# A change to a kernel

A Trainium2 kernel in raw Bass. Each change is traced through the code before it is run; then its result is given, and at the end why.

## The inputs

From the reference program:

~~~python
kernel_name = 'mk_xattn_seq_d2_seqx_r4_a7b5fe'
~~~

The reference program's inputs, by name, type and shape:

~~~text
x: float32 [16, 128, 512]
ctx_2048: float32 [16, 128, 512]
mask_1x1xSxS2_fc1: float32 [1, 1, 128, 128]
mask_Bx1xSxS2_ff1: float32 [16, 1, 128, 128]
mask_BxS2_bf1: bool [16, 128]
L0_xattn_ln1_s: float32 [512]
L0_xattn_ln1_b: float32 [512]
L0_xattn_w_qkv: float32 [512, 1536]
L0_xattn_b_qkv: float32 [1536]
L0_xattn_w_ao: float32 [512, 512]
L0_xattn_b_ao: float32 [512]
L0_xattn_ln2_s: float32 [512]
L0_xattn_ln2_b: float32 [512]
L0_xattn_w_q: float32 [512, 512]
L0_xattn_b_q: float32 [512]
L0_xattn_w_kv: float32 [512, 1024]
L0_xattn_b_kv: float32 [1024]
L0_xattn_w_co: float32 [512, 512]
L0_xattn_b_co: float32 [512]
L0_xattn_ln3_s: float32 [512]
L0_xattn_ln3_b: float32 [512]
L0_xattn_w1: float32 [512, 2048]
L0_xattn_b1: float32 [2048]
L0_xattn_w2: float32 [2048, 512]
L0_xattn_b2: float32 [512]
L1_xattn_Wq: float32 [512, 512]
L1_xattn_Wk: float32 [512, 512]
L1_xattn_Wv: float32 [512, 512]
L1_xattn_Wo: float32 [512, 512]
L1_xattn_ln_gamma: float32 [512]
L1_xattn_ln_beta: float32 [512]
L1_xattn_gate: float32 [1]
~~~

## The kernel

This version passes the check below. Parts that the changes do not touch are left out, as marked.

~~~python
from contextlib import ExitStack
import concourse.bass as bass
from concourse import mybir
NB, T, H = 16, 128, 512
NH, HD = 16, 32
KC = H // 128
GB = 2
GT = GB * T
NG = NB // GB
FF = 4 * H
NPAIR = FF // 256
SLOTS = 8
STG = 4
EPS = 1e-5
SCALE = float(HD) ** -0.5
GELU_A, GELU_C = 0.044715, 0.7978845608028654
UNITS = {"A": dict(q=0, k=1, v=2, o=3), "B": dict(q=4, k=5, v=6, o=7), "D": dict(k=16, v=17, q=18, o=19)}
W1_UNIT = [8, 10, 12, 14]
W2_UNIT = [9, 11, 13, 15]
COL = dict(ln1_s=0, ln1_b=4, ln2_s=8, ln2_b=12, ln3_s=16, ln3_b=20, lna_s=24, lna_b=28,
           A_q=32, A_k=36, B_q=40, B_k=44, b1=48)
NCOL = 48 + FF // 128
ROW = dict(A_v=0, A_o=1, B_v=2, B_o=3, C_o=4)
ROW_SLOT = dict(A_v=0, A_o=1, B_v=0, B_o=2, C_o=1)
class Mark:
    def __init__(self, counter, value):
        self.counter, self.value = counter, value
class Counter:
    def __init__(self, sem, strides):
        self.sem, self.n, self.strides = sem, 0, strides
class Marks:
    def __init__(self, nc, ctx):
        self.nc, self.ctx = nc, ctx
        self.counters, self.made = [], []
        self.loop = None
        self.waited = {}
    def counter(self, name, attention=0, hidden=0):
        c = Counter(self.ctx.enter_context(self.nc.semaphore(name)), dict(attention=attention, hidden=hidden))
        c.name = name
        self.counters.append(c)
        return c
    def now(self, *counters):
        return [Mark(c, c.n) for c in counters]
    def up(self, instruction, counter, by=1):
        instruction.then_inc(counter.sem, by)
        counter.n += by
        mark = Mark(counter, counter.n)
        if self.loop:
            self.made.append(mark)
        return mark
    def wait(self, engine, *marks):
        for mark in marks:
            if mark is None:
                continue
            c = mark.counter
            key = (engine.engine, c.name)
            if self.waited.get(key, 0) >= mark.value:
                continue
            self.waited[key] = mark.value
            value = mark.value
            if self.loop and c.strides[self.loop[1]]:
                self.moving.add(c.name)
                assert mark.value > 0, c.name
                value = self.loop[0] * c.strides[self.loop[1]] + value
            engine.wait_ge(c.sem, value)
    def run(self, kind, turns, body):
        before = {c.name: c.n for c in self.counters}
        with self.nc.Fori(0, turns) as i:
            self.loop, self.waited, self.made, self.moving = (i, kind), {}, [], set()
            body(i)
        for c in self.counters:
            grown = c.n - before[c.name]
            assert grown == c.strides[kind] or (grown == 0 and c.name not in self.moving), (c.name, kind, grown)
            c.n += grown * (turns - 1)
            for mark in self.made:
                if mark.counter is c:
                    mark.value += grown * (turns - 1)
        self.loop, self.waited, self.made = None, {}, []
def build(nc, x, enc, mask_a, mask_b, mask_d, weights, columns, rows, gate, ident_in, out):
    f32, f32r, u8 = mybir.dt.float32, mybir.dt.float32r, mybir.dt.uint8
    ALU, ACT, AX = mybir.AluOpType, mybir.ActivationFunctionType, mybir.AxisListType
    pe, dve, act, pool, sp = nc.tensor, nc.vector, nc.scalar, nc.gpsimd, nc.sync
    ctx = ExitStack()
    with ctx:
        def sb(name, shape, dt=f32):
            return ctx.enter_context(nc.sbuf_tensor(name, shape, dt))
        whi = sb("weights_hi", [128, SLOTS, KC, H], f32r)
        wlo = sb("weights_lo", [128, SLOTS, KC, H], f32r)
        raw = sb("weights_raw", [128, STG, H])
# ... lines 90 to 93 left out
        qT = sb("qT", [128, 2, KC, GT])
        kT = sb("kT", [128, 2, KC, GT])
        vv = sb("v", [128, 2, GB, H])
        prob = sb("prob", [128, 2, NH * T])
        probT = sb("probT", [128, 2, 512])
        lnx = sb("ln_tile", [128, 2, H])
        res = sb("residual", [128, 2, H])
        msk = sb("mask", [128, 2, T])
        mbias = sb("mask_bias", [128, 2, T])
        mrow = sb("mask_rows", [128, 2, T], u8)
        cols = sb("columns", [128, NCOL])
        brow = sb("bias_rows", [128, 3, H])
        ident = sb("identity", [128, 128])
# ... lines 107 to 113 left out
        gatec = sb("gate", [128, 2])
        ps = ctx.enter_context(nc.psum_tensor("psum", [128, 8, 512], f32))
        S_BANK = 0
        T_BANK = 4
        U_BANK = 6
        xs = [x] + [nc.dram_tensor(f"stream{n}", (NB * T, H), f32, kind="Internal").ap() for n in (1, 2, 3)] + [out]
        m = Marks(nc, ctx)
        up, wait = m.up, m.wait
        c_const = m.counter("constants_loaded")
        c_power = m.counter("minus_half_set")
        c_small = m.counter("constants_made")
        c_raw = [m.counter(f"raw{k}_loaded", attention=16) for k in range(STG)]
        c_whi = m.counter("w_hi", attention=4)
        c_wlo = m.counter("w_lo", attention=4)
        c_wld = m.counter("w_lo_by_dve")
        c_lnx = [m.counter(f"ln_tile{t}_loaded", attention=32, hidden=32) for t in range(2)]
        c_rawx = [m.counter(f"raw_tile{t}_loaded", attention=32) for t in range(2)]
# ... lines 131 to 164 left out
        c_x = m.counter("stream_updated", attention=4, hidden=4)
# ... lines 166 to 174 left out
        for c, by in [(c, 1) for c in (c_pv, c_o, c_tr, c_scores, c_exp, c_rt, c_x, c_clo, c_pta, c_ptd)] + [(c, 16) for c in c_store]:
            sp.sem_inc(c.sem, by)
            c.n += by
        bank_free = [[] for _ in range(8)]
        at = {}
        def get(key):
            return at.get(key)
        for dst, src in ((ident[:, :], ident_in), (cols[:, :], columns), (gatec[:, 0:1], gate.to_broadcast([128, 1])),
                         (msk[:, 0, :], mask_a)):
            const = up(sp.dma_start(dst, src), c_const, 16)
        def load_bias_row(name):
            return up(sp.dma_start(brow[:, ROW_SLOT[name], :], rows[ROW[name]:ROW[name] + 1, :].to_broadcast([128, H])), c_const, 16)
        pool.memset(power[:, :], -0.5).then_inc(c_power.sem, 1)
        pool.wait_ge(c_power.sem, 1)
        for name in ("A_v", "A_o", "B_o"):
            const = load_bias_row(name)
        def fixed(engine):
            if m.loop:
                engine.nop(nofuse=True)
        def load_tile(t, src, row, counter):
            wait(sp, get(("lnx free", t)))
            at["lnx", t] = up(sp.dma_start(lnx[:, t, :], src[bass.ds(row, T), :]), counter[t], 16)
        def load_weight(unit, chunk, buf):
            wait(sp, get(("raw free", buf)))
            at["raw", buf] = up(sp.dma_start(raw[:, buf, :], weights[unit, chunk, :, :]) if isinstance(unit, int)
                                else sp.dma_start(raw[:, buf, :], weights[bass.ds(unit, 1), chunk, :, :].rearrange("a p n -> (a p) n")),
                                c_raw[buf], 16)
        def split_weight(slot, chunk, buf, by=pool, counter=None):
            if isinstance(slot, int):
                dst_hi, dst_lo = whi[:, slot, chunk, :], wlo[:, slot, chunk, :]
            else:
                dst_hi, dst_lo = (w[:, bass.ds(slot, 1), chunk, :].rearrange("p a n -> p (a n)") for w in (whi, wlo))
            free = None if m.loop else get(("slot free", slot))
            wait(act, at["raw", buf], free)
            hi = up(act.activation(dst_hi, raw[:, buf, :], ACT.Copy), c_whi)
            wait(by, hi, at["raw", buf])
            at["w"] = at["w", slot if isinstance(slot, int) else "loop"] = at["raw free", buf] = up(
                by.tensor_tensor(dst_lo, raw[:, buf, :], dst_hi.bitcast(f32), ALU.subtract), counter or c_wlo)
        def statistics():
            for t in range(GB):
                wait(dve, at["lnx", t], get("xhat"))
                a = up(dve.bn_stats(stats[:, t, :], lnx[:, t, :]), c_stat)
            for t in range(GB):
                wait(dve, a)
                fixed(dve)
                b = up(dve.bn_aggr(mv[:, t, :], stats[:, t, :]), c_stat)
            wait(pool, b)
            fixed(pool)
            c = up(pool.tensor_scalar(rstd[:, :], mv[:, :, 1], EPS, None, ALU.add), c_rstd)
            wait(pool, c)
            at["rstd"] = up(pool.tensor_tensor(rstd[:, :], rstd[:, :], power[:, :], ALU.pow), c_rstd)
        def normalise():
            for t in range(GB):
                wait(dve, at["rstd"])
                at["xhat"] = at["tile", t] = up(dve.tensor_scalar(
                    lnx[:, t, :], lnx[:, t, :], mv[:, t, 0:1], rstd[:, t:t + 1], ALU.subtract, ALU.mult), c_xhat)
        def fill_transpose(t, ln):
            wait(pe, at["tile", t] if ln else at["lnx", t], *bank_free[T_BANK + t])
            for c in range(KC):
                last = pe.transpose(ps[:, T_BANK + t, 128 * c:128 * c + 128], lnx[:, t, 128 * c:128 * c + 128], ident[:, :])
            at["ft", t] = up(last, c_ft if ln else c_fr)
        def fill_split(t, ln, buf, ln_name):
            hi, lo = (v[:, buf, :, T * t:T * t + T] for v in (xhi, xlo))
            src = ps[:, T_BANK + t, :].rearrange("p (c n) -> p c n", c=KC)
            free = at.get(("inputs free", buf))
            if ln:
                y = lnx[:, t, :].rearrange("p (c n) -> p c n", c=KC)
                g0, b0 = COL[ln_name + "_s"], COL[ln_name + "_b"]
                wait(act, at["ft", t])
                for c in range(KC):
                    last = act.activation(y[:, c, :], src[:, c, :], ACT.Identity, bias=cols[:, b0 + c:b0 + c + 1],
                                          scale=cols[:, g0 + c:g0 + c + 1])
                done = up(last, c_y)
                bank_free[T_BANK + t] = [done]
                wait(dve, done, free)
                a = up(dve.tensor_copy(hi, y), c_fhi)
                wait(pool, a, free)
                b = up(pool.tensor_tensor(lo, y, hi.bitcast(f32), ALU.subtract), c_flo)
                at["lnx free", t] = b
            else:
                at["lnx free", t] = at["ft", t]
                wait(act, at["ft", t], free)
                a = up(act.activation(hi, src, ACT.Copy), c_rhi)
                wait(dve, a, free)
                b = up(dve.tensor_tensor(lo, src, hi.bitcast(f32), ALU.subtract), c_rlo)
                bank_free[T_BANK + t] = [b]
            at["inputs", buf, t] = b
            at["inputs hi", buf, t] = a
        def project(phase, name, half, g_par, buf, bank, parts=(0, 1)):
            slot = UNITS[phase][name] % SLOTS
            if 0 in parts:
                wait(pe, *[at["inputs", buf, t] for t in (range(GB) if name != "v" else [half])], *bank_free[bank])
            for part in parts:
                if name == "v":
                    tok = slice(T * half, T * half + T)
                    todo = [(c, ps[:, bank, :], a[:, buf, c, tok], w[:, slot, c, :], 3 * c + n)
                            for c in range(2 * part, 2 * part + 2) for n, (a, w) in enumerate(((xhi, whi), (xhi, wlo), (xlo, whi)))]
                else:
                    o = slice(128 * (2 * half + part), 128 * (2 * half + part) + 128)
                    todo = [(c, ps[:, bank, GT * part:GT * part + GT], w[:, slot, c, o], a[:, buf, c, :], 3 * c + n)
                            for c in range(KC) for n, (w, a) in enumerate(((whi, xhi), (whi, xlo), (wlo, xhi)))]
                for c, dst, stationary, moving, n in todo:
                    last = pe.matmul(dst, stationary, moving, start=n == 0, stop=n == 3 * KC - 1)
            if 1 not in parts:
                return
            done = up(last, c_u)
            at["inputs free", buf] = at["slot free", slot] = done
            if name == "v":
                old = get(("v free", g_par))
                if phase == "D":
                    wait(act, done, old)
                    e = up(act.activation(vv[:, g_par, half, :], ps[:, bank, :], ACT.Copy), c_uv)
                else:
                    wait(dve, done, old)
                    e = up(dve.tensor_tensor(vv[:, g_par, half, :], ps[:, bank, :], brow[:, ROW_SLOT[phase + "_v"], :], ALU.add), c_ud)
            else:
                dst = (qT if name == "q" else kT)[:, g_par, 2 * half:2 * half + 2, :]
                wait(act, done, get(("qk free", g_par)))
                if phase == "D":
                    e = up(act.activation(dst, ps[:, bank, :].rearrange("p (c n) -> p c n", c=2), ACT.Copy), c_ua)
                else:
                    col = COL[f"{phase}_{name}"] + 2 * half
                    for k in range(2):
                        last = act.activation(dst[:, k, :], ps[:, bank, GT * k:GT * k + GT], ACT.Identity,
                                              bias=cols[:, col + k:col + k + 1])
                    e = up(last, c_ua)
            at[name, g_par] = e
            bank_free[bank] = [e]
        def unit_list(phase):
            if phase == "A":
                return [("q", 0, None), ("q", 1, None), ("k", 0, None), ("k", 1, None), ("v", 0, None), ("v", 1, None)]
            return [("k", 0, 0), ("k", 1, 0), ("v", 0, 0), ("v", 1, 0), ("q", 0, 1), ("q", 1, 1)]
        def mask_bias(phase, b, par):
            if phase == "B":
                wait(dve, at["mask", par], get(("mask bias free", par)))
                at["mask bias", par] = up(dve.tensor_scalar(mbias[:, par, :], msk[:, par, :], 1.0, 10000.0, ALU.subtract, ALU.mult), c_mb)
            if phase == "D":
                row = mrow[:, par, :]
                wait(dve, at["mask", par], get(("mask bias free", par)))
                a = at["mask free", par] = up(dve.tensor_scalar(mbias[:, par, :], row, 1.0, 3e38, ALU.subtract, ALU.mult), c_mb)
                wait(dve, a)
                at["mask bias", par] = up(dve.tensor_scalar(mbias[:, par, :], mbias[:, par, :], 4.0, None, ALU.mult), c_mb2)
        def period(phase, b, k, prev, cur=True, units=None, fills=(), weight=None, extra=()):
            par, gp, half = k % 2, (k // 2) % 2, k % 2
            pp = 1 - par
            pgp, phalf = ((k - 1) // 2) % 2, (k - 1) % 2
            P, Pp = prob[:, par, :], prob[:, pp, :]
            heads = lambda v: v.rearrange("p (h n) -> p h n", n=T)
            if prev:
                pph, pb = prev
                wait(sp, get(("stored", pp)))
                at["res", pp] = up(sp.dma_start(res[:, pp, :], xs["ABCD".index(pph)][bass.ds(pb * T, T), :]), c_res[pp], 16)
            for t in range(GB if fills else 0):
                src, row, ln_name, buf = fills
                load_tile(t, src, row + t * T, c_lnx if ln_name else c_rawx)
            if weight:
                load_weight(weight[0], weight[2], k % STG)
            if cur:
                wait(pe, at["q", gp], at["k", gp], at["v", gp], *(f for j in range(4) for f in bank_free[j]))
                for c in range(KC):
                    for j in range(4):
                        r, tk = slice(32 * j, 32 * j + 32), slice(T * half, T * half + T)
                        last = pe.matmul(ps[:, S_BANK + j, T * c:T * c + T], qT[r, gp, c, tk], kT[r, gp, c, tk], start=True, stop=True)
                scores = up(last, c_scores)
# ... lines 339 to 342 left out
                for h in range(2):
                    s = slice(1024 * h, 1024 * h + 1024)
                    wait(dve, scores, at["mask bias", par if phase != "A" else 0], get(("prob free", par)), const)
                    other = (msk[:, par if phase == "B" else 0, :] if phase != "D" else mbias[:, par, :])
                    at["masked", h] = up(dve.scalar_tensor_tensor(
# ... lines 348 to 354 left out
                if phase != "D":
                    for h in range(2):
                        s = slice(1024 * h, 1024 * h + 1024)
                        wait(pool, at["masked", h], at["mask bias", par if phase == "B" else 0])
                        mb = mbias[:, par if phase == "B" else 0, :]
                        at["masked", h] = up(pool.tensor_tensor(heads(P[:, s]), heads(P[:, s]),
# ... lines 361 to 364 left out
            def row_max(h):
                wait(dve, at["masked", h], get(("max free", par)))
                at["max", h] = up(dve.tensor_reduce(negmax[:, par, 8 * h:8 * h + 8], heads(P[:, 1024 * h:1024 * h + 1024]),
                                                    AX.X, ALU.max, negate=True), c_max)
            def exps(q):
                wait(act, at["max", q // 2], at["masked", q // 2], get(("total free", par)))
                for s in range(4 * q, 4 * q + 4):
                    last = act.activation(P[:, T * s:T * s + T], P[:, T * s:T * s + T], ACT.Exp,
                                          bias=negmax[:, par, s:s + 1], accum_out=total[:, par, s:s + 1])
                at["exp"] = up(last, c_exp)
            def unit(n, bank, parts=(0, 1)):
                if units:
                    uph, lst, ugp = units
                    name, hf, buf = lst[n]
                    project(uph, name, hf, ugp, ugp if buf is None else buf, bank, parts)
            def transpose_prob(c):
                bank = T_BANK + c % 2
                wait(pe, at["prob", pp], *bank_free[bank])
                for j in range(4):
                    last = pe.transpose(ps[:, bank, T * j:T * j + T], Pp[:, T * (4 * j + c):T * (4 * j + c) + T], ident[:, :])
# ... lines 385 to 387 left out
                if c % 2 == 0:
                    wait(act, done, get(("probT free", 0)))
                    e = up(act.activation(probT[:, 0, :], ps[:, bank, :], ACT.Copy), c_pta)
                else:
                    wait(dve, done, get(("probT free", 1)))
                    e = up(dve.tensor_copy(probT[:, 1, :], ps[:, bank, :]), c_ptd)
                bank_free[bank] = [e]
                at["probT", c % 2] = e
            def times_v(c):
                wait(pe, at["probT", c % 2], *(bank_free[0] if c == 0 else []))
                for j in range(4):
                    o = (4 * c + j) * HD
                    last = pe.matmul(ps[32 * j:32 * j + 32, 0, T * c:T * c + T], vv[:, pgp, phalf, o:o + HD],
                                     probT[:, c % 2, T * j:T * j + T], start=True, stop=True)
                at["pv"] = at["probT free", c % 2] = up(last, c_pv)
                if c == KC - 1 and phalf == 1:
                    at["v free", pgp] = at["pv"]
            def context_split():
                wait(act, at["pv"], get("ctx free"))
                a = up(act.activation(chi[:, 0, :], ps[:, 0, :], ACT.Copy), c_chi)
                wait(dve, a, get("ctx free"))
                at["ctx"] = up(dve.tensor_tensor(clo[:, 0, :], ps[:, 0, :], chi[:, 0, :].bitcast(f32), ALU.subtract), c_clo)
                bank_free[0] = [at["ctx"]]
# ... lines 411 to 414 left out
            if prev:
                transpose_prob(0)
                transpose_prob(1)
            if cur:
                row_max(0)
                exps(0)
            unit(1, U_BANK + 1)
            if cur:
                row_max(1)
            if prev:
                times_v(0)
                times_v(1)
                transpose_prob(2)
                transpose_prob(3)
            if normal:
                normalise()
            if cur:
                exps(1)
            unit(2, U_BANK, parts=(0,))
            if prev:
                times_v(2)
                times_v(3)
                context_split()
            unit(2, U_BANK, parts=(1,))
            if cur:
                exps(2)
            for t in range(GB if fills else 0):
                fill_transpose(t, normal)
                fill_split(t, normal, fills[3], fills[2])
            if cur:
                exps(3)
            if prev:
                slot = UNITS[pph]["o"] % SLOTS
                if pph != "D":
                    wait(pool, at["res", pp], const)
                    resb = up(pool.tensor_tensor(res[:, pp, :], res[:, pp, :], brow[:, ROW_SLOT[pph + "_o"], :], ALU.add), c_resb)
                wait(pe, at["ctx"], *bank_free[U_BANK + 1])
                n = 0
                for c in range(KC):
# ... lines 454 to 458 left out
                if pph != "D":
                    wait(dve, done, resb)
                    e = up(dve.tensor_tensor(res[:, pp, :], ps[:, U_BANK + 1, :], res[:, pp, :], ALU.add), c_x)
                else:
                    wait(dve, done, at["res", pp])
                    e = up(dve.scalar_tensor_tensor(res[:, pp, :], ps[:, U_BANK + 1, :], gatec[:, 1:2], res[:, pp, :],
                                                    ALU.mult, ALU.add), c_x)
                bank_free[U_BANK + 1] = [e]
                wait(sp, e)
                at["stored", pp] = up(sp.dma_start(xs["ABCD".index(pph) + 1][bass.ds(pb * T, T), :], res[:, pp, :]), c_store[pp], 16)
            if cur:
# ... lines 470 to 474 left out
                for h in range(2):
                    s = slice(1024 * h, 1024 * h + 1024)
                    rb = rtotal[:, par, 8 * h:8 * h + 8].unsqueeze(2).to_broadcast([128, 8, T])
                    at["prob", par] = up(dve.tensor_tensor(heads(P[:, s]), heads(P[:, s]), rb, ALU.mult), c_prob)
            if weight:
                split_weight(weight[1], weight[2], k % STG)
            for f in extra:
                f()
        def load_mask(phase, b, k):
            p, row = (k + 1) % 2, bass.ds((b + 1) * T, T)
            wait(sp, get(("mask free", p)))
            if phase == "B":
                ins = sp.dma_start(msk[:, p, :], mask_b[row, :])
            else:
                ins = sp.dma_start(mrow[:, p, :], mask_d[:, row].to_broadcast([128, T]))
            at["mask", p] = up(ins, c_mload[p], 16)
        def weight_now(units, chunks=range(KC)):
            todo = [(u, c) for u in units for c in chunks]
            for n, (u, c) in enumerate(todo):
                load_weight(u, c, n % STG)
                split_weight(u % SLOTS, c, n % STG)
        def attention(phase, first_prev, last_units, kv, q, next_kv, weights_from, weights_after, last_fills):
            lst = unit_list(phase)
            def step(b, k, i=None):
                odd = k % 2
                gp_next = (k // 2 + 1) % 2
                fills = ()
                if odd:
                    buf = (k // 2) % 2 if phase == "A" else 0
                    fills = (kv[0], (b - 1 + 2 * GB) * T, kv[1], buf)
                elif phase != "A":
                    fills = (q[0], (b + GB) * T, q[1], 1)
                weight = None
                if weights_from is not None:
                    u = b // 4 if i is None else i + (k == 0)
                    weight = (u + weights_from, u + weights_from % SLOTS, k)
                return dict(units=(phase, lst[3 * odd:3 * odd + 3], gp_next), fills=fills, weight=weight)
            if first_prev is None:
                pv, o, tr, sc, ex, rt = m.now(c_pv, c_o, c_tr, c_scores, c_exp, c_rt)
                at.update({("probT free", 0): pv, ("probT free", 1): pv, "ctx free": o, ("prob free", 1): tr,
                           ("v free", 1): pv, ("qk free", 1): sc, ("max free", 1): ex, ("total free", 1): rt})
                at["stored", 0], at["stored", 1] = m.now(*c_store)
                finished = {U_BANK + 1: m.now(c_x), 0: m.now(c_clo), T_BANK: m.now(c_pta), T_BANK + 1: m.now(c_ptd)}
            if phase == "B":
                at["mask free", 1], at["mask bias free", 1] = m.now(c_masked, c_biased)
            if phase == "D":
                at["mask bias free", 1], = m.now(c_masked)
                at["mask free", 1], = m.now(c_mb)
                load_mask("D", -1, 3)
            period(phase, 0, 0, first_prev, **step(0, 0))
            if first_prev is None:
                for bank, marks in finished.items():
                    bank_free[bank] = bank_free[bank] + marks
            if weights_from is not None:
                for slot in range(weights_from % SLOTS, weights_from % SLOTS + 4):
                    wait(act, get(("slot free", slot)))
                    wait(pool, get(("slot free", slot)))
            def body(i):
                for k in (1, 2, 3, 4):
                    b = i * 4 + k
                    period(phase, b, k % 4, (phase, i * 4 + (k - 1)), **step(b, k % 4, i))
            m.run("attention", 3, body)
            kw = step(13, 1)
            kw["fills"] = next_kv
            period(phase, 13, 1, (phase, 12), **kw)
            if phase == "A":
                wait(sp, *m.now(c_ud))
                b_v = load_bias_row("B_v")
                wait(dve, b_v)
            for b in (14, 15):
                kw = step(b, b % 4)
                kw["units"], kw["fills"] = None, last_fills[b - 14]
                if last_units:
                    wait(pe, at["w"])
                    kw["units"] = (last_units, unit_list(last_units)[3 * (b - 14):3 * (b - 14) + 3], 0)
                if weights_after:
                    kw["extra"] = [lambda u=weights_after[b - 14]: weight_now([u])]
                period(phase, b, b % 4, (phase, b - 1), **kw)
            wait(pe, at["w"])
        hx = lambda n: prob[:, 0, 512 * (n % 4):512 * (n % 4) + 512]
        hw = lambda n: prob[:, 1, 512 * (n % 4):512 * (n % 4) + 512]
        def pair(g, gp, jp, cur=True, ahead=1, last=2):
            bank = U_BANK + jp % 2
            if cur:
                slot = W1_UNIT[jp // 2] % SLOTS
                wait(pe, at["inputs", gp, 0], at["inputs", gp, 1], *bank_free[bank], None if m.loop else get(("w", slot)))
                for e in range(2):
                    o = slice(128 * (2 * (jp % 2) + e), 128 * (2 * (jp % 2) + e) + 128)
                    n = 0
                    for c in range(KC):
                        for w, a in ((whi, xhi), (whi, xlo), (wlo, xhi)):
                            mm = pe.matmul(ps[:, bank, GT * e:GT * e + GT], w[:, slot, c, o], a[:, gp, c, :],
                                           start=n == 0, stop=n == 3 * KC - 1)
                            n += 1
                h = at["slot free", slot] = at["inputs free", gp] = up(mm, c_h)
            if ahead:
                q = (jp - 1) % 4
                wait(act, at["tanh in", q])
                th = up(act.activation(hw(q), hw(q), ACT.Tanh, scale=GELU_A * GELU_C), c_th)
            if cur:
                wait(act, h, get(("hx free", jp % 4)))
                for e in range(2):
                    col = COL["b1"] + 2 * jp + e
                    ins = act.activation(hx(jp)[:, GT * e:GT * e + GT], ps[:, bank, GT * e:GT * e + GT], ACT.Identity,
                                         bias=cols[:, col:col + 1])
                x_ = up(ins, c_hx)
                bank_free[bank] = [x_]
                wait(act, x_, get(("hw free", jp % 4)))
                sq = up(act.activation(hw(jp), hx(jp), ACT.Square), c_sq)
            if ahead:
                wait(dve, th, at["hx", q])
                y = up(dve.scalar_tensor_tensor(hw(q), hw(q), 1.0, hx(q), ALU.add, ALU.mult), c_gy)
                at["hx free", q] = y
                gb = (jp - 1) % 2
                wait(dve, y, get(("gelu free", gb)))
                ghi = up(dve.tensor_scalar(chi[:, gb, :], hw(q), 0.5, None, ALU.mult), c_ghi)
            if cur:
                wait(dve, sq, x_)
                at["tanh in", jp % 4] = up(dve.scalar_tensor_tensor(hw(jp), hw(jp), 1.0 / GELU_A, hx(jp), ALU.add, ALU.mult), c_in)
                at["hx", jp % 4] = x_
            if ahead:
                wait(dve, ghi, get(("gelu free", gb)))
                at["gelu", gb] = at["hw free", q] = up(dve.scalar_tensor_tensor(
                    clo[:, gb, :], hw(q), 0.5, chi[:, gb, :].bitcast(f32), ALU.mult, ALU.subtract), c_glo)
            if last:
                j2, g2 = (jp - 2) % NPAIR, gp if jp >= 2 else 1 - gp
                slot, gb = W2_UNIT[j2 // 2] % SLOTS, jp % 2
                for t in range(GB):
                    acc = 2 * g2 + t
                    wait(pe, at["gelu ready", gb], *(bank_free[acc] if j2 == 0 else []), None if m.loop else get(("w", slot)))
                    n = 0
                    for e in range(2):
                        tok = slice(GT * e + T * t, GT * e + T * t + T)
                        for a, w in ((chi, whi), (chi, wlo), (clo, whi)):
                            mm = pe.matmul(ps[:, acc, :], a[:, gb, tok], w[:, slot, 2 * (j2 % 2) + e, :],
                                           start=j2 == 0 and n == 0, stop=j2 == NPAIR - 1 and n == 5)
                            n += 1
                at["gelu free", gb] = at["slot free", slot] = up(mm, c_w2)
            if ahead:
                at["gelu ready", (jp - 1) % 2] = at["gelu", (jp - 1) % 2]
        def mlp_out(g, g2):
            done = at["gelu free", 1]
            for t in range(GB):
                wait(pool, at["res", t])
                rb = up(pool.tensor_tensor(res[:, t, :], res[:, t, :], brow[:, ROW_SLOT["C_o"], :], ALU.add), c_resb)
                wait(dve, done, rb)
                e = up(dve.tensor_tensor(res[:, t, :], ps[:, 2 * g2 + t, :], res[:, t, :], ALU.add), c_x)
                bank_free[2 * g2 + t] = [e]
                wait(sp, e)
                at["stored", t] = up(sp.dma_start(xs[3][bass.ds(g * GT + t * T, T), :], res[:, t, :]), c_store[t], 16)
        def mlp_residual(g):
            for t in range(GB):
                wait(sp, at["stored", t])
                at["res", t] = up(sp.dma_start(res[:, t, :], xs[2][bass.ds(g * GT + t * T, T), :]), c_res[t], 16)
        def group(g, gp, fills, first=False, weights=None):
            for jp in range(NPAIR):
                if jp == 0 and not first:
                    mlp_residual(g - 1)
                if jp == 0:
                    src, row, ln_name, buf = fills
                    for t in range(GB):
                        load_tile(t, src, row + t * T, c_lnx)
                pair(g, gp, jp, ahead=not (first and jp == 0), last=not (first and jp < 2))
                if jp == 1 and not first:
                    mlp_out(g - 1, 1 - gp)
                if jp == 2:
                    statistics()
                if jp == 3:
                    normalise()
                if jp == 4:
                    for t in range(GB):
                        fill_transpose(t, True)
                        fill_split(t, True, buf, ln_name)
                if weights and jp in weights:
                    weight_now([weights[jp]])
        for t in range(GB):
            load_tile(t, x, t * T, c_lnx)
        wait(dve, const)
        at["mask bias", 0] = up(dve.tensor_scalar(mbias[:, 0, :], msk[:, 0, :], 1.0, 10000.0, ALU.subtract, ALU.mult), c_small)
        wait(act, const)
        tanh = up(act.activation(gatec[:, 1:2], gatec[:, 0:1], ACT.Tanh), c_small)
        wait(dve, tanh)
        wait(pe, const)
        def weight_start(unit):
            for c in range(KC):
                load_weight(unit, c, c)
            for c in range(KC):
                split_weight(unit % SLOTS, c, c, by=dve, counter=c_wld)
        weight_start(0)
        for g in range(2):
            if g:
                for t in range(GB):
                    load_tile(t, x, (GB * g + t) * T, c_lnx)
            statistics()
            normalise()
            for t in range(GB):
                fill_transpose(t, True)
                fill_split(t, True, g, "ln1")
            if g == 0:
                weight_start(1)
                weight_start(2)
        for n, (name, hf, _) in enumerate(unit_list("A")):
            wait(pe, at["w", UNITS["A"][name]])
            project("A", name, hf, 0, 0, U_BANK + n % 2)
        weight_start(3)
        wait(pe, at["w"])
        attention("A", None, "B", (x, "ln1"), None, (enc, 0, None, 0), 4, None,
                  [(xs[1], 0, "ln2", 1), (enc, GT, None, 0)])
        load_mask("B", -1, 3)
        attention("B", ("A", NB - 1), None, (enc, None), (xs[1], "ln2"), (xs[2], 0, "ln3", 0), 8, [12, 13],
                  [(), ()])
        period("B", NB, 0, ("B", NB - 1), cur=False)
        weight_now([14, 15])
        wait(sp, *m.now(c_resb))
        wait(pool, load_bias_row("C_o"))
        group(0, 0, (xs[2], GT, "ln3", 1), first=True)
        at["stored", 0], at["stored", 1] = m.now(*c_store)
        def body(i):
            for k in (1, 2):
                group(i * 2 + k, k % 2, (xs[2], (i * 2 + (k + 1)) * GT, "ln3", (k + 1) % 2))
        m.run("hidden", 3, body)
        group(NG - 1, 1, (enc, 0, "lna", 0), weights={3: 16, 4: 17, 5: 18, 7: 19})
# ... lines 697 to 699 left out
        pair(NG, 0, 0, cur=False)
        pair(NG, 0, 1, cur=False, ahead=False)
# ... lines 702 to 705 left out
        for n, (name, hf, buf) in enumerate(unit_list("D")):
            wait(pe, at["w", UNITS["D"][name] % SLOTS])
            project("D", name, hf, 0, buf, U_BANK + n % 2)
        for t in range(GB):
            load_tile(t, enc, GT + t * T, c_lnx)
        statistics()
        normalise()
        for t in range(GB):
            fill_transpose(t, True)
            fill_split(t, True, 0, "lna")
        wait(pe, at["w"])
        attention("D", None, None, (enc, "lna"), (xs[3], None), (), None, None, [(), ()])
        period("D", NB, 0, ("D", NB - 1), cur=False)
        for p in range(2):
            wait(sp, at["stored", p])
def kernel(x, ctx_2048, mask_1x1xSxS2_fc1, mask_Bx1xSxS2_ff1, mask_BxS2_bf1, **p):
    import numpy as np
    import concourse.bacc as bacc
    from concourse.bass_utils import run_bass_kernel_spmd
    a = {k.removeprefix("L0_xattn_").replace("L1_xattn_", "L1_"): np.asarray(v) for k, v in p.items()}
    def unit(w, r, c):
        return w[H * r:H * r + H, H * c:H * c + H].reshape(KC, 128, H)
    blocks = [unit(a["w_qkv"], 0, 0), unit(a["w_qkv"], 0, 1), unit(a["w_qkv"], 0, 2), unit(a["w_ao"], 0, 0),
# ... lines 729 to 733 left out
    columns = np.concatenate([v.reshape(-1, 128).T for v in (
        a["ln1_s"], a["ln1_b"], a["ln2_s"], a["ln2_b"], a["ln3_s"], a["ln3_b"], a["L1_ln_gamma"], a["L1_ln_beta"],
        b_qkv[:H], b_qkv[H:2 * H], a["b_q"], b_kv[:H], a["b1"])], axis=1)
# ... lines 737 to 739 left out
        mask_a=np.asarray(mask_1x1xSxS2_fc1).reshape(T, T), mask_b=np.asarray(mask_Bx1xSxS2_ff1).reshape(NB * T, T),
        mask_d=np.asarray(mask_BxS2_bf1).reshape(1, NB * T).view(np.uint8),
        weights=np.stack(blocks), columns=columns, rows=rows, gate=a["L1_gate"].reshape(1, 1),
        ident=np.eye(128, dtype=np.float32))
    nc = bacc.Bacc("TRN2", target_bir_lowering=False, num_devices=1, dynamic_dma_scratch_size=1024)
    arrays = {f"{k}_in": np.ascontiguousarray(v) for k, v in arrays.items()}
    args = [nc.dram_tensor(k, v.shape, mybir.dt.from_np(v.dtype), kind="ExternalInput").ap() for k, v in arrays.items()]
    args.append(nc.dram_tensor("result", (NB * T, H), mybir.dt.float32, kind="ExternalOutput").ap())
# ... lines 748 to 751 left out
~~~

## The check

Each version is built for the chip and then run in the instruction-level simulator with its race detector on. The run must end, and the outputs must be finite and agree with the reference within bounds. A version can fail by a data race, a semaphore race, a deadlock, NaN or inf, wrong values, a read of memory that it has not written, or a refusal by the build. The simulator fills memory that was never written with NaN and refuses most reads of bytes that still belong to an earlier tile. The race detector takes semaphore waits and drains, with what follows from them, as order. Queue order serves between TensorE's matmuls and transposes, except in the row-tile case below; on another engine it does not order a compute instruction's write after an earlier compute instruction's read, whatever the distance. It also counts as data races, when nothing orders them, two engines on one PSUM bank and 32-partition quadrant, reads included; two matmuls from different row tiles of one tiling mode into one bank and quadrant; and two Pool instructions in which different Q7 cores both read or both write the same 16 partitions, the cores being counted from each operand's start partition. A wait on an engine's compute instruction covers its earlier compute instructions. Most reads of SBUF or PSUM bytes last written under another tensor's name are refused, padding included.

## Change 1, to the kernel above

~~~diff
--- before.py
+++ after.py
@@ -119,7 +119,9 @@
         xs = [x] + [nc.dram_tensor(f"stream{n}", (NB * T, H), f32, kind="Internal").ap() for n in (1, 2, 3)] + [out]
         m = Marks(nc, ctx)
         up, wait = m.up, m.wait
+        c_first = m.counter("identity_and_columns_loaded")
         c_const = m.counter("constants_loaded")
+        c_start = [m.counter(f"unit{u}_of_start_loaded") for u in (1, 2)]
         c_power = m.counter("minus_half_set")
         c_small = m.counter("constants_made")
         c_raw = [m.counter(f"raw{k}_loaded", attention=16) for k in range(STG)]
@@ -179,15 +181,10 @@
         at = {}
         def get(key):
             return at.get(key)
-        for dst, src in ((ident[:, :], ident_in), (cols[:, :], columns), (gatec[:, 0:1], gate.to_broadcast([128, 1])),
-                         (msk[:, 0, :], mask_a)):
-            const = up(sp.dma_start(dst, src), c_const, 16)
         def load_bias_row(name):
             return up(sp.dma_start(brow[:, ROW_SLOT[name], :], rows[ROW[name]:ROW[name] + 1, :].to_broadcast([128, H])), c_const, 16)
         pool.memset(power[:, :], -0.5).then_inc(c_power.sem, 1)
         pool.wait_ge(c_power.sem, 1)
-        for name in ("A_v", "A_o", "B_o"):
-            const = load_bias_row(name)
         def fixed(engine):
             if m.loop:
                 engine.nop(nofuse=True)
@@ -314,7 +311,7 @@
                 a = at["mask free", par] = up(dve.tensor_scalar(mbias[:, par, :], row, 1.0, 3e38, ALU.subtract, ALU.mult), c_mb)
                 wait(dve, a)
                 at["mask bias", par] = up(dve.tensor_scalar(mbias[:, par, :], mbias[:, par, :], 4.0, None, ALU.mult), c_mb2)
-        def period(phase, b, k, prev, cur=True, units=None, fills=(), weight=None, extra=()):
+        def period(phase, b, k, prev, cur=True, units=None, fills=(), weight=None, pieces=(), hidden=()):
             par, gp, half = k % 2, (k // 2) % 2, k % 2
             pp = 1 - par
             pgp, phalf = ((k - 1) // 2) % 2, (k - 1) % 2
@@ -329,6 +326,18 @@
                 load_tile(t, src, row + t * T, c_lnx if ln_name else c_rawx)
             if weight:
                 load_weight(weight[0], weight[2], k % STG)
+            pieces = list(pieces)
+            spare = [n for n in range(STG) if n != k % STG]
+            for piece, buf in zip(pieces, spare):
+                load_weight(*piece, buf)
+            def split_piece(n):
+                if n < len(pieces):
+                    split_weight(pieces[n][0] % SLOTS, pieces[n][1], spare[n % 3])
+                    if n + 3 < len(pieces):
+                        load_weight(*pieces[n + 3], spare[n])
+            def ride(place):
+                if place in hidden:
+                    hidden[place]()
             if cur:
                 wait(pe, at["q", gp], at["k", gp], at["v", gp], *(f for j in range(4) for f in bank_free[j]))
                 for c in range(KC):
@@ -418,6 +427,8 @@
             if cur:
                 row_max(0)
                 exps(0)
+            split_piece(0)
+            ride("early")
             unit(1, U_BANK + 1)
             if cur:
                 row_max(1)
@@ -430,6 +441,8 @@
                 normalise()
             if cur:
                 exps(1)
+            split_piece(1)
+            ride("middle")
             unit(2, U_BANK, parts=(0,))
             if prev:
                 times_v(2)
@@ -438,11 +451,14 @@
             unit(2, U_BANK, parts=(1,))
             if cur:
                 exps(2)
+            split_piece(2)
+            ride("before output")
             for t in range(GB if fills else 0):
                 fill_transpose(t, normal)
                 fill_split(t, normal, fills[3], fills[2])
             if cur:
                 exps(3)
+            split_piece(3)
             if prev:
                 slot = UNITS[pph]["o"] % SLOTS
                 if pph != "D":
@@ -478,8 +494,7 @@
                     at["prob", par] = up(dve.tensor_tensor(heads(P[:, s]), heads(P[:, s]), rb, ALU.mult), c_prob)
             if weight:
                 split_weight(weight[1], weight[2], k % STG)
-            for f in extra:
-                f()
+            ride("late")
         def load_mask(phase, b, k):
             p, row = (k + 1) % 2, bass.ds((b + 1) * T, T)
             wait(sp, get(("mask free", p)))
@@ -493,7 +508,7 @@
             for n, (u, c) in enumerate(todo):
                 load_weight(u, c, n % STG)
                 split_weight(u % SLOTS, c, n % STG)
-        def attention(phase, first_prev, last_units, kv, q, next_kv, weights_from, weights_after, last_fills):
+        def attention(phase, first_prev, last_units, kv, q, next_kv, weights_from, last_fills, last_steps=({}, {})):
             lst = unit_list(phase)
             def step(b, k, i=None):
                 odd = k % 2
@@ -533,7 +548,9 @@
                 for k in (1, 2, 3, 4):
                     b = i * 4 + k
                     period(phase, b, k % 4, (phase, i * 4 + (k - 1)), **step(b, k % 4, i))
+            wait(pe, at["w"])
             m.run("attention", 3, body)
+            split_in_loop = at["w"]
             kw = step(13, 1)
             kw["fills"] = next_kv
             period(phase, 13, 1, (phase, 12), **kw)
@@ -545,14 +562,12 @@
                 kw = step(b, b % 4)
                 kw["units"], kw["fills"] = None, last_fills[b - 14]
                 if last_units:
-                    wait(pe, at["w"])
+                    wait(pe, split_in_loop)
                     kw["units"] = (last_units, unit_list(last_units)[3 * (b - 14):3 * (b - 14) + 3], 0)
-                if weights_after:
-                    kw["extra"] = [lambda u=weights_after[b - 14]: weight_now([u])]
-                period(phase, b, b % 4, (phase, b - 1), **kw)
-            wait(pe, at["w"])
-        hx = lambda n: prob[:, 0, 512 * (n % 4):512 * (n % 4) + 512]
-        hw = lambda n: prob[:, 1, 512 * (n % 4):512 * (n % 4) + 512]
+                period(phase, b, b % 4, (phase, b - 1), **kw, **last_steps[b - 14])
+        hidden_x, hidden_w = (v[:, :, :, :].rearrange("p g c n -> p (g c n)") for v in (qT, kT))
+        hx = lambda n: hidden_x[:, 512 * (n % 4):512 * (n % 4) + 512]
+        hw = lambda n: hidden_w[:, 512 * (n % 4):512 * (n % 4) + 512]
         def pair(g, gp, jp, cur=True, ahead=1, last=2):
             bank = U_BANK + jp % 2
             if cur:
@@ -585,7 +600,7 @@
                 wait(dve, th, at["hx", q])
                 y = up(dve.scalar_tensor_tensor(hw(q), hw(q), 1.0, hx(q), ALU.add, ALU.mult), c_gy)
                 at["hx free", q] = y
-                gb = (jp - 1) % 2
+                gb = jp % 2
                 wait(dve, y, get(("gelu free", gb)))
                 ghi = up(dve.tensor_scalar(chi[:, gb, :], hw(q), 0.5, None, ALU.mult), c_ghi)
             if cur:
@@ -598,9 +613,9 @@
                     clo[:, gb, :], hw(q), 0.5, chi[:, gb, :].bitcast(f32), ALU.mult, ALU.subtract), c_glo)
             if last:
                 j2, g2 = (jp - 2) % NPAIR, gp if jp >= 2 else 1 - gp
-                slot, gb = W2_UNIT[j2 // 2] % SLOTS, jp % 2
+                slot, gb = W2_UNIT[j2 // 2] % SLOTS, (jp - 1) % 2
                 for t in range(GB):
-                    acc = 2 * g2 + t
+                    acc = 2 * (1 - g2) + t
                     wait(pe, at["gelu ready", gb], *(bank_free[acc] if j2 == 0 else []), None if m.loop else get(("w", slot)))
                     n = 0
                     for e in range(2):
@@ -611,37 +626,38 @@
                             n += 1
                 at["gelu free", gb] = at["slot free", slot] = up(mm, c_w2)
             if ahead:
-                at["gelu ready", (jp - 1) % 2] = at["gelu", (jp - 1) % 2]
+                at["gelu ready", jp % 2] = at["gelu", jp % 2]
         def mlp_out(g, g2):
-            done = at["gelu free", 1]
+            done = at["gelu free", 0]
             for t in range(GB):
                 wait(pool, at["res", t])
                 rb = up(pool.tensor_tensor(res[:, t, :], res[:, t, :], brow[:, ROW_SLOT["C_o"], :], ALU.add), c_resb)
                 wait(dve, done, rb)
-                e = up(dve.tensor_tensor(res[:, t, :], ps[:, 2 * g2 + t, :], res[:, t, :], ALU.add), c_x)
-                bank_free[2 * g2 + t] = [e]
+                e = up(dve.tensor_tensor(res[:, t, :], ps[:, 2 * (1 - g2) + t, :], res[:, t, :], ALU.add), c_x)
+                bank_free[2 * (1 - g2) + t] = [e]
                 wait(sp, e)
                 at["stored", t] = up(sp.dma_start(xs[3][bass.ds(g * GT + t * T, T), :], res[:, t, :]), c_store[t], 16)
         def mlp_residual(g):
             for t in range(GB):
                 wait(sp, at["stored", t])
                 at["res", t] = up(sp.dma_start(res[:, t, :], xs[2][bass.ds(g * GT + t * T, T), :]), c_res[t], 16)
-        def group(g, gp, fills, first=False, weights=None):
-            for jp in range(NPAIR):
-                if jp == 0 and not first:
+        def group(g, gp, fills, start=0, weights=None):
+            first = start > 0
+            for jp in range(start, NPAIR):
+                if jp == 0:
                     mlp_residual(g - 1)
-                if jp == 0:
+                if jp == start:
                     src, row, ln_name, buf = fills
                     for t in range(GB):
                         load_tile(t, src, row + t * T, c_lnx)
-                pair(g, gp, jp, ahead=not (first and jp == 0), last=not (first and jp < 2))
+                pair(g, gp, jp)
                 if jp == 1 and not first:
                     mlp_out(g - 1, 1 - gp)
-                if jp == 2:
+                if jp == (2 if not first else 4):
                     statistics()
-                if jp == 3:
+                if jp == (3 if not first else 5):
                     normalise()
-                if jp == 4:
+                if jp == (4 if not first else 6):
                     for t in range(GB):
                         fill_transpose(t, True)
                         fill_split(t, True, buf, ln_name)
@@ -649,45 +665,75 @@
                     weight_now([weights[jp]])
         for t in range(GB):
             load_tile(t, x, t * T, c_lnx)
+        for c in range(KC):
+            at["raw", c] = up(act.dma_start(raw[:, c, :], weights[0, c, :, :]), c_raw[c], 16)
+        whole = [up(act.dma_start(prob[:, u - 1, :].rearrange("p (c n) -> p c n", c=KC), weights[u].rearrange("c p n -> p c n")),
+                    c_start[u - 1], 16) for u in (1, 2)]
+        for dst, src in ((ident[:, :], ident_in), (cols[:, :], columns)):
+            first = up(sp.dma_start(dst, src), c_first, 16)
+        for dst, src in ((gatec[:, 0:1], gate.to_broadcast([128, 1])), (msk[:, 0, :], mask_a)):
+            up(sp.dma_start(dst, src), c_const, 16)
+        for name in ("A_v", "A_o", "B_o"):
+            const = load_bias_row(name)
+        def split_start(unit):
+            src = prob[:, unit - 1, :].rearrange("p (c n) -> p c n", c=KC)
+            for c in range(KC):
+                wait(act, whole[unit - 1])
+                hi = up(act.activation(whi[:, unit, c, :], src[:, c, :], ACT.Copy), c_whi)
+                wait(pool, hi, whole[unit - 1])
+                at["w"] = at["w", unit] = at["prob free", unit - 1] = up(
+                    pool.tensor_tensor(wlo[:, unit, c, :], src[:, c, :], whi[:, unit, c, :].bitcast(f32), ALU.subtract), c_wlo)
+        wait(act, first)
+        wait(pe, first)
+        statistics()
+        normalise()
+        for c in range(KC):
+            split_weight(0, c, c, by=dve, counter=c_wld)
+        for t in range(GB):
+            fill_transpose(t, True)
+            fill_split(t, True, 0, "ln1")
+        for t in range(GB):
+            load_tile(t, x, (GB + t) * T, c_lnx)
+        for c in range(KC):
+            load_weight(3, c, c)
         wait(dve, const)
         at["mask bias", 0] = up(dve.tensor_scalar(mbias[:, 0, :], msk[:, 0, :], 1.0, 10000.0, ALU.subtract, ALU.mult), c_small)
+        for n, (name, hf, _) in enumerate(unit_list("A")):
+            if hf == 0 and name != "q":
+                split_start(UNITS["A"][name])
+            wait(pe, at["w", UNITS["A"][name]])
+            project("A", name, hf, 0, 0, U_BANK + n % 2)
+            if (name, hf) == ("k", 1):
+                statistics()
+                normalise()
+                for t in range(GB):
+                    fill_transpose(t, True)
+                    fill_split(t, True, 1, "ln1")
+        for c in range(KC):
+            split_weight(3, c, c, by=dve, counter=c_wld)
         wait(act, const)
         tanh = up(act.activation(gatec[:, 1:2], gatec[:, 0:1], ACT.Tanh), c_small)
         wait(dve, tanh)
-        wait(pe, const)
-        def weight_start(unit):
-            for c in range(KC):
-                load_weight(unit, c, c)
-            for c in range(KC):
-                split_weight(unit % SLOTS, c, c, by=dve, counter=c_wld)
-        weight_start(0)
-        for g in range(2):
-            if g:
-                for t in range(GB):
-                    load_tile(t, x, (GB * g + t) * T, c_lnx)
-            statistics()
-            normalise()
-            for t in range(GB):
-                fill_transpose(t, True)
-                fill_split(t, True, g, "ln1")
-            if g == 0:
-                weight_start(1)
-                weight_start(2)
-        for n, (name, hf, _) in enumerate(unit_list("A")):
-            wait(pe, at["w", UNITS["A"][name]])
-            project("A", name, hf, 0, 0, U_BANK + n % 2)
-        weight_start(3)
         wait(pe, at["w"])
-        attention("A", None, "B", (x, "ln1"), None, (enc, 0, None, 0), 4, None,
-                  [(xs[1], 0, "ln2", 1), (enc, GT, None, 0)])
+        attention("A", None, "B", (x, "ln1"), None, (enc, 0, None, 0), 4, [(xs[1], 0, "ln2", 1), (enc, GT, None, 0)])
         load_mask("B", -1, 3)
-        attention("B", ("A", NB - 1), None, (enc, None), (xs[1], "ln2"), (xs[2], 0, "ln3", 0), 8, [12, 13],
-                  [(), ()])
-        period("B", NB, 0, ("B", NB - 1), cur=False)
-        weight_now([14, 15])
+        def hidden_first(jp):
+            wait(act, get(("qk free", jp // 2)))
+            pair(0, 0, jp, ahead=False, last=False)
+        attention("B", ("A", NB - 1), None, (enc, None), (xs[1], "ln2"), (xs[2], 0, "ln3", 0), 8, [(), ()],
+                  [dict(hidden={"middle": lambda: hidden_first(0)}),
+                   dict(hidden={"early": lambda: pair(0, 0, 1, ahead=False, last=False),
+                                "middle": lambda: pair(0, 0, 1, cur=False, last=False)},
+                        pieces=[(12, c) for c in range(KC)])])
+        period("B", NB, 0, ("B", NB - 1), cur=False, pieces=[(13, c) for c in range(KC)],
+               hidden={"early": lambda: hidden_first(2), "before output": lambda: hidden_first(3)})
         wait(sp, *m.now(c_resb))
         wait(pool, load_bias_row("C_o"))
-        group(0, 0, (xs[2], GT, "ln3", 1), first=True)
+        at["gelu free", 0] = at["ctx free"]
+        pair(0, 0, 2, cur=False)
+        pair(0, 0, 3, cur=False)
+        group(0, 0, (xs[2], GT, "ln3", 1), start=4, weights={4: 14, 5: 15})
+        wait(pe, at["w"])
         at["stored", 0], at["stored", 1] = m.now(*c_store)
         def body(i):
             for k in (1, 2):
@@ -714,7 +760,7 @@
             fill_transpose(t, True)
             fill_split(t, True, 0, "lna")
         wait(pe, at["w"])
-        attention("D", None, None, (enc, "lna"), (xs[3], None), (), None, None, [(), ()])
+        attention("D", None, None, (enc, "lna"), (xs[3], None), (), None, [(), ()])
         period("D", NB, 0, ("D", NB - 1), cur=False)
         for p in range(2):
             wait(sp, at["stored", p])
~~~

### Trace

1. Hunks in order.
 - New counters `c_first` and `c_start[0..1]`; the constant DMAs move later.
 - `period` loses `extra` and gains `pieces` (raw buffers, split into slots) and `hidden` (callbacks at "early", "middle", "before output", "late").
 - `attention`: the final `wait(pe, at["w"])` goes; one is placed before `m.run`, and `split_in_loop` is used for `last_units`.
 - `hx`/`hw` move from `prob` to `qT`/`kT`.
 - gelu buffers flip parity, and accumulator banks become `2 * (1 - g2) + t`.
 - `group` takes `start`.
 - The prologue is rewritten: unit 0 through `raw`, units 1 and 2 through `prob`, unit 3 later.
 - Four hidden pairs start inside phase B.

2. Constants. `c_first` gets two increments of 16, so `first` is 32. `wait(act, first)` and `wait(pe, first)` precede the reads of `cols` and `ident`. `c_const` now reaches 2*16 + 3*16 = 80. The dve reads of `msk` and `brow` A_v follow `wait(dve, const)`; the tanh follows `wait(act, const)`; pool waits `const` before A_o. PE reads nothing guarded by `const`.

3. Raw buffers at the start. The act DMAs bring `c_raw[c]` to 16, and `split_weight(0, c, c, by=dve)` waits for that. `load_weight(3, c, c)` waits on `("raw free", c)`, the dve subtract that followed the wait for 16. So the increments to 32 cannot meet the earlier wait, and the raw bytes are not overwritten early. `dst_hi` goes to act and `dst_lo` to dve, on separate counters.

4. Is `prob` safe as staging? `prob[:, 0]` and `prob[:, 1]` hold 2048 floats each, the size of KC*H, viewed p c n. act and pool both wait `whole[unit - 1]`. `("prob free", 0)` becomes `c_wlo` 4, and period 0's dve writes wait for it. `("prob free", 1)` is overwritten by the `tr` mark in `at.update`. Does that lose the pool reads of `prob[:, 1]`? PE waited `at["w", 2]` (`c_wlo` 8) before projecting v, and dve waits on later `scores` from PE, so those reads are ordered before masked writes.

5. Start of the tiles. The second `load_tile` waits `lnx free`, the pool lo subtract, which waited the dve copy. The second `statistics` waits `xhat`, which orders the reuse of `stats`. Inputs buffer 1 is filled after k1 and banks 4, 5 wait `bank_free`. Counts before loop A: `c_flo` 4, `c_xhat` 4, `c_u` 6, all as before. `c_wlo` is 8, then 9 after period 0. At trip 1, raw 0 waits 4 + 9 = 13, exactly trip 0's k=0 split.

6. Removed PE wait, phase A. The loop splits units 4, 5, 6 and chunk 0 of unit 7. `split_in_loop` has its value adjusted by `run` and is waited before periods 14 and 15 project slots 5, 6, 4. Slot 7 gets chunks 1 to 3 in periods 13 to 15 and is first read in loop B, after the new `wait(pe, at["w"])`.

7. Removed PE wait, phase B. `pair(0, 0, 0)` in period 14 reads slot 0, of which only chunk 0 was split outside the loop, so `("w", 0)` covers too little. Does anything cover chunks 1 to 3? The pair waits `at["inputs", 0, t]`, the pool `c_flo` subtracts of period 13, later on Pool than every loop split. A wait on an engine's compute instruction covers its earlier compute instructions, and those pool splits waited act's hi. Slots 1 and 2 close likewise. Slot 3 has a `("w", 3)` mark from period 15.

8. `hx`/`hw` in B. hx(0), hx(1) are `qT[:, 0, 0:2]` and `qT[:, 0, 2:4]`; hx(2), hx(3) lie in `qT[:, 1]`; `hw` does the same in `kT`. Period 13 has gp 0; periods 14, 15 have gp 1 and `units` None. Period 14 waits `("qk free", 0)`, period 16 waits `("qk free", 1)`. The line that sets these marks in `period` is left out; nothing printed contradicts the last scores of each pair. The first hidden dve write to `hw` waits `sq`.

9. `pieces`. Period 15: spare buffers 0, 1, 2; chunks 0 to 2 of unit 12 load there, chunk 3 reloads buffer 0 after split 0. Slot 4's last q projection was in period 13 and `slot free` is waited. Period 16: spare 1, 2, 3, unit 13 into slot 5, last read earlier. Every load waits its own `raw free`.

10. Gelu parity. Period 15 "middle" makes pair 0 into buffer 1 while `context_split` uses buffer 0. After period 16, `pair(0,0,2,cur=False)` makes pair 1 into buffer 0, waiting the assigned `ctx free`, and multiplies j2=0 from buffer 1. jp=3: pair 2 into buffer 1 after `gelu free` 1, j2=1 from buffer 0. jp=4: pair 3 into 0, j2=2 from 1. Group 1 jp=0: j2=6 from (−1)%2 = 1, made at jp=7. jp=1: j2=7 from 0, matching `at["gelu free", 0]` in `mlp_out`.

11. Banks. Group 0 accumulates in 2, 3 and `mlp_out(0, 0)` reads 2, 3. Group 1 uses 0, 1. In the loop, group 1's `bank_free[0]` is a pre-loop `c_clo` mark. Does trip 1 lack order after the dve read in the previous trip's second group? PE has since waited gelu marks made later on dve. The stride of `c_clo` is left out; it does not grow in the hidden loop, so the printed assert would need a zero stride. A nonzero hidden stride would serve no printed use.

12. Group 0. jp=4 loads tiles; unit 14 is split then and waited as `("w", 6)` at jp=6. Unit 15 is split at jp=5, needed from group 1 jp=0, after `wait(pe, at["w"])`. Slot 5 at jp=6 has its mark. h, hx, sq, gy, glo and w2 counts keep pair order 0 to 7, so the loop's shifted waits hold: at the first loop pair, `tanh in` 3 is pair 7's and `hx free` 0 is pair 4's.

13. Phase D reuse. act writes `kT[:, 0]` after `done` from PE. Before that projection PE ran j2=7, which waited `gelu ready` 0, the last dve read of `hw`. The stale `qk free` is therefore harmless. `context_split` writes `chi[:, 0]` after `pv`, behind the last w2 matmul on PE, whose matmuls the Trainium skill's TensorE page says complete in program order.

14. Deadlock: outside the loops each wait names a mark already emitted, and the loop waits checked above are for earlier increments. Three more semaphores and no new SBUF add little.

15. Weighing. The riskiest new access is the read of `wlo` slot 0 in period 14 with its general wait gone; the wait on `at["inputs", 0, t]` closes it. Remaining doubt lies in the hidden setting of `qk free` and the unseen stride of `c_clo`. No fault found; a pass is expected.

Verdict before the run: it passes the check (chance of passing: 82 in 100).

### Result

The version passed the check.

## Why change 1 passed

A near version failed with a data race:

~~~text
RaceCondition: Single-core race (core 0)
WRITE(weights_raw) without proper synchronization with prior op WRITE(weights_raw) that updates raw3_loaded to 160, but this WRITE only waited on raw3_loaded >= 144. Both are SDMA packets (numbered per (queue, engine) ring, over the whole run, in the order their producers registered them): prior is packets on HWDGE queue of SP (qSPDynamicHW) engines 0,1,2,3,4,5,6,7,8,9,10,11,12,13,14,15 (#170 on engine 0); current is packets on HWDGE queue of SP (qSPDynamicHW) engines 0,1,2,3,4,5,6,7,8,9,10,11,12,13,14,15 (#174 on engine 0): same ring (engine 0), but no packet from #170 up to (not including) # [cut]
[cut]
~~~

From that version to this one:

~~~diff
--- before.py
+++ after.py
@@ -328,9 +328,12 @@
                 load_weight(weight[0], weight[2], k % STG)
             pieces = list(pieces)
-            for n, piece in enumerate(pieces):
-                load_weight(*piece, n)
+            spare = [n for n in range(STG) if n != k % STG]
+            for piece, buf in zip(pieces, spare):
+                load_weight(*piece, buf)
             def split_piece(n):
                 if n < len(pieces):
-                    split_weight(pieces[n][0] % SLOTS, pieces[n][1], n)
+                    split_weight(pieces[n][0] % SLOTS, pieces[n][1], spare[n % 3])
+                    if n + 3 < len(pieces):
+                        load_weight(*pieces[n + 3], spare[n])
             def ride(place):
                 if place in hidden:
~~~

The place most easily broken is period 15 of phase B, which streams two kinds of weights through the four `raw` buffers. With `k` = 3, `load_weight(weight[0], weight[2], k % STG)` puts chunk 3 of unit 11 in buffer 3, and `split_weight` reads it only at the end of the period. `spare = [n for n in range(STG) if n != k % STG]` keeps the pieces of unit 12 in buffers 0, 1 and 2. Chunk 3 reloads `spare[0]` only after its split has set a fresh `("raw free", 0)`.

The near version used `load_weight(*piece, n)`, so piece 3 also took buffer 3. The `("raw free", 3)` mark still came from the preceding split of that buffer, so the wait did not cover the load in flight. The counts fit the message: two prologue loads, four in phase A and four in phase B make 10 × 16 = 160 on `raw3_loaded`; 144 is the load of period 11. The message names the buffer and counts; that the later write is piece 3 follows from this recount.

The rule comes from the message and the Trainium skill's DMA page: two DMA writes to the same bytes are not ordered by sharing a queue, only by a wait for completion. Period 16 passes no `weight`, so its four pieces had no such rival.

On a chip. No chip run of this version is shown, and a pass in the simulator leaves that open.

The trace in hindsight. The forecast was right. Step 9 decided it in part: it listed buffers 0, 1, 2 and the reload after split 0. Its closing ground, "Every load waits its own `raw free`", is true but also holds in the near version that raced. It did not say that buffer 3 holds a load in flight under an old mark, and step 15 put the main risk elsewhere.

Step 6 is false in "The loop splits units 4, 5, 6": chunk 0 of unit 4 is split in period 0, and the loop does its chunks 1 to 3. In step 5, `c_u` is 6 only before period 0: that period projects further units, so the count is higher when the loop starts.

Steps 8 and 11 leaned on left-out lines, the `qk free` marks and the stride of `c_clo`. The pass settles for the checker that neither breaks this run.

To carry over. When extra loads join a rotating set of staging buffers, check for each period that no new load takes a buffer whose regular load is issued but not yet consumed. A "free" mark left by the previous consumer does not cover that load.
